# A change to a kernel

A Trainium2 kernel in Tile for eight cores. Each change is traced through the code before it is run; then its result is given, and at the end why.

## The inputs

From the reference program:

~~~python
kernel_name = 'mk_flamingo_gated_d1_seqx_r4_957b65'
~~~

The reference program's inputs, by name, type and shape, before any split over the cores:

~~~text
x: bfloat16 [4, 512, 512]
ctx_2048: bfloat16 [4, 1601, 512]
g_xattn: bfloat16 [1]
g_ffn: bfloat16 [1]
L0_xattn_q_w: bfloat16 [512, 512]
L0_xattn_q_b: bfloat16 [512]
L0_xattn_k_w: bfloat16 [512, 512]
L0_xattn_k_b: bfloat16 [512]
L0_xattn_v_w: bfloat16 [512, 512]
L0_xattn_v_b: bfloat16 [512]
L0_xattn_k_img_w: bfloat16 [512, 512]
L0_xattn_k_img_b: bfloat16 [512]
L0_xattn_v_img_w: bfloat16 [512, 512]
L0_xattn_v_img_b: bfloat16 [512]
L0_xattn_o_w: bfloat16 [512, 512]
L0_xattn_o_b: bfloat16 [512]
L0_xattn_norm_q_w: bfloat16 [512]
L0_xattn_norm_k_w: bfloat16 [512]
L0_xattn_norm_k_img_w: bfloat16 [512]
L0_ffn_w_gate: bfloat16 [512, 8]
L0_ffn_w_gate_up: bfloat16 [8, 512, 512]
L0_ffn_w_down: bfloat16 [8, 256, 512]
L0_ffn_w_sh_gate_up: bfloat16 [512, 2048]
L0_ffn_w_sh_down: bfloat16 [1024, 512]
~~~

## The kernel

This version passes the check below. Lines that stand in the diff are not repeated here, as marked.

~~~python
import concourse.bass as bass
import concourse.tile as tile
from concourse import mybir
from concourse.libnrt import PhysicalAddress, get_dma_mask_from_physical
from concourse.masks import make_identity
from contextlib import ExitStack
F32 = mybir.dt.float32
BF = mybir.dt.bfloat16
AF = mybir.ActivationFunctionType
OP = mybir.AluOpType
H = 512
NH = 16
HD = 32
IMG = 257
TXTH = 672
QC = 128
NC = 2
E = 8
LIM = 76.0
NBO = 7
def input_shard_spec():
    return {
        "x": (("core_a", "core_b"), "hbm", None),
        "ctx_2048": (("core_a", "core_b"), None, None),
    }
def kernel(tc, ins, outs):
    nc = tc.nc
    out = outs[0]
    with ExitStack() as st:
# ... lines 30 to 53 stand in the diff
        ctx = ins["ctx_2048"][0]
        cn_ = pc.tile([128, 8, H], BF, name="cn", tag="big0")
        cn = cn_[:, 0:NBO, :]
        ident = pc.tile([128, 128], BF, name="ident")
        make_identity(nc, ident[:])
        nc.vector.memset(cn[:, NBO - 1, :], 0.0)
        wnat = {}
        def load_w(name, eng):
            nat = pc.tile([128, 4, 512], BF, name="wnat", tag=f"wgu{7 - len(wnat)}")
            eng.dma_start(out=nat[:], in_=ins[name][:, :].rearrange("(o p) c -> p o c", p=128))
            wnat[name] = nat
        names = ["L0_xattn_norm_k_w", "L0_xattn_k_b", "L0_xattn_norm_q_w", "L0_xattn_norm_k_img_w",
                 "L0_xattn_k_img_b", "L0_xattn_v_b", "L0_xattn_v_img_b"]
        NKW, KB, NQW, NKIW, KIB, VB, VIB = range(7)
        vrow = pc.tile([8, H], BF, name="vrow")
        gt = pc.tile([128, 2], BF, name="gt")
        qb_bc = pc.tile([128, H], BF, name="qb_bc")
        ob_bc = pc.tile([128, H], BF, name="ob_bc")
        xs = pc.tile([128, NC, H], BF, name="xs")
        for i, n in enumerate(names):
            nc.scalar.dma_start(out=vrow[i:i + 1, :], in_=ins[n][:].unsqueeze(0))
        nc.scalar.dma_start(out=qb_bc[:], in_=ins["L0_xattn_q_b"][:].partition_broadcast(128))
        nc.scalar.dma_start(out=xs[:], in_=ins["x"][0].rearrange("(t p) c -> p t c", p=128))
        load_w("L0_xattn_k_w", nc.sync)
        nc.sync.dma_start(out=cn[:, 1:6, :], in_=ctx[bass.ds(par * TXTH + IMG, 640), :].rearrange("(b p) c -> p b c", p=128))
        nc.sync.dma_start(out=cn[0:32, 6, :], in_=ctx[bass.ds(par * TXTH + IMG + 640, 32), :])
        load_w("L0_xattn_q_w", nc.sync)
        nc.sync.dma_start(out=cn[64:65, 6, :], in_=ctx[256:257, :])
        nc.sync.dma_start(out=cn[:, 0, :], in_=ctx[bass.ds(par * 128, 128), :])
        load_w("L0_xattn_v_w", nc.sync)
        load_w("L0_xattn_k_img_w", nc.sync)
        load_w("L0_xattn_v_img_w", nc.sync)
        load_w("L0_xattn_o_w", nc.sync)
        nc.gpsimd.dma_start(out=gt[:, 0:1], in_=ins["g_xattn"][:].partition_broadcast(128))
        nc.gpsimd.dma_start(out=gt[:, 1:2], in_=ins["g_ffn"][:].partition_broadcast(128))
# ... lines 89 to 97 stand in the diff
            for j in range(4):
                nc.gpsimd.memset(hs[j * 32:(j + 1) * 32, oc, oc * 4 + j:oc * 4 + j + 1], 1.0)
        V = pc.tile([128, NBO + 1, NH, 33], BF, name="V")
        nc.gpsimd.memset(V[:, 0:6, :, 32:33], 1.0)
        nc.gpsimd.memset(V[:, 6:8, :, :], 0.0)
        nc.gpsimd.memset(V[0:64, 6, :, 32:33], 1.0)
        nc.gpsimd.memset(V[64:65, 7, :, 32:33], 1.0)
        iota = pc.tile([128, E], F32, name="iota")
        nc.gpsimd.iota(iota[:], [[1, E]], base=0, channel_multiplier=0, allow_small_or_imprecise_dtypes=True)
        kk = pc.tile([128, 8, NH], F32, name="kk")
        nc.vector.memset(kk[:, 6:8, :], 0.0)
        sq_ = pc.tile([128, 4, 896], BF, name="sq", tag="big2")
        sq = sq_[:, :, 0:840]
        nc.vector.memset(sq[:, :, 800:840], 0.0)
        ssk = pc.tile([128, 8], F32, name="ssk")
        nc.vector.memset(ssk[:], 1.0)
        nlk = pc.tile([128, 1], F32, name="nlk")
        nc.vector.memset(nlk[:], 0.0)
        nlq = pc.tile([128, 1], F32, name="nlq")
        nc.vector.memset(nlq[:], 0.0)
        tg = pc.tile([128, NC], F32, name="tg")
        nc.scalar.activation(tg[:], gt[:], AF.Tanh)
        cnt = [0]
        def evict(out_, in_):
            cnt[0] += 1
            if cnt[0] % 2 == 0:
                nc.vector.tensor_copy(out_, in_)
            else:
                nc.scalar.copy(out_, in_)
# ... lines 127 to 140 stand in the diff
        def layernorm(dst, src):
            stats = small.tile([128, 6], F32, name="stats", tag="stats")
            nc.vector.bn_stats(stats[:], src)
            mv = small.tile([128, 2], F32, name="mv", tag="mv")
            nc.vector.bn_aggr(mv[:], stats[:])
            ve = small.tile([128, 1], F32, name="ve", tag="ve")
            nc.vector.tensor_scalar_add(ve[:], mv[:, 1:2], 1e-5)
            rs = small.tile([128, 1], F32, name="rs", tag="rs")
            rsqrt(rs[:], ve[:])
# ... lines 150 to 159 stand in the diff
        qsm = pc.tile([128, 4], F32, name="qsm")
        vbs = pc.tile([128, 4], F32, name="vbs")
        cT = pc.tile([128, 4, 1024], BF, name="cT", tag="big1")
        qss = pc.tile([128, NC, NH], F32, name="qss")
        def ctx_t(b):
            rows = 65 if b == 6 else 128
            t = tp_tile()
            for cc in range(4):
                nc.tensor.transpose(t[:, cc * 128:cc * 128 + rows], cn[0:rows, b, cc * 128:(cc + 1) * 128], ident[0:rows, 0:rows])
            evict(cT[:, :, b * 128:b * 128 + rows], t[:, 0:512].rearrange("p (c k) -> p c k", c=4)[:, :, 0:rows])
        def vectors():
            t = tp_tile()
            for oc in range(4):
# ... lines 173 to 189 stand in the diff
                for cc in range(4):
                    nc.tensor.matmul(kp[:, oc:oc + 1], w[:, cc, oc * 128:(oc + 1) * 128], cT[:, cc, 832:833],
# ... lines 192 to 199 stand in the diff
            for i, b in enumerate(blks):
                c0, rows = {6: (768, 32), 7: (768, 65)}.get(b, (b * 128, 128))
                for oc in range(4):
                    nc.tensor.matmul(ssp[0:rows, i * 16:(i + 1) * 16], sq[:, oc, c0:c0 + rows], hs[:, oc, :],
                                     start=first, stop=i == len(blks) - 1 and oc == 3, skip_group_check=True)
                    first = False
            parts, c0 = [], blks[0]
            n = len(blks) - 1
            parts.append((slice(0, 128), slice(c0, c0 + n), ssp[:, 0:n * 16].rearrange("p (b h) -> p b h", h=NH)))
            lr = slice(0, 32) if blks[-1] == 6 else slice(64, 65)
# ... lines 210 to 220 stand in the diff
            if i == 0:
                nc.vector.reduce_max(nrm[:, 0, :], kk[:].rearrange("p b h -> p h b"), axis=mybir.AxisListType.X)
            t = tp_tile()
            nc.tensor.transpose(t[0:NH, 0:128], nrm[:, i, :], ident[:])
            nc.vector.reduce_max(dst[0:NH, :], t[0:NH, 0:128], axis=mybir.AxisListType.X)
        def x_t(c):
            xn = small.tile([128, H], BF, name="xn", tag="xn")
            layernorm(xn[:], xs[:, c, :])
            t = tp_tile()
            for cc in range(4):
                nc.tensor.transpose(t[:, cc * 128:(cc + 1) * 128], xn[:, cc * 128:(cc + 1) * 128], ident[:])
            xnT = small.tile([128, 4, QC], BF, name="xnT", tag="aT")
            evict(xnT[:], t[:, 0:512].rearrange("p (c k) -> p c k", c=4))
            return xnT
# ... lines 235 to 243 stand in the diff
            nc.vector.tensor_scalar_add(ss[:], ss[:], 512e-6)
            rq = small.tile([128, 1], F32, name="rq", tag="rq")
            rsqrt(rq[:], ss[:])
            qn = small.tile([128, H], BF, name="qn", tag="attn")
            nc.vector.tensor_scalar_mul(qn[:], qf[:], rq[:])
            return qn
        def q_t(c, qn):
# ... lines 251 to 265 stand in the diff
            for oc in range(4):
                nc.tensor.matmul(qs_ps[:, 0:NH], sqq[:, oc, :], hs[:, oc, :], start=oc == 0, stop=oc == 3)
            nc.vector.tensor_copy(qss[:, c, :], qs_ps[:, 0:NH])
        def vproj(b, w):
            vp = pp_tile()
            n = 32 if b == 6 else 128
            for cc in range(4):
                nc.tensor.matmul(vp[0:n, :], cT[:, cc, b * 128:b * 128 + n], w[:, cc, :], start=cc == 0, stop=cc == 3)
            evict(V[0:n, b, :, 0:32], vp[0:n, :].rearrange("p (h d) -> p h d", h=NH))
        def vlone(w):
            vp = pp_tile()
# ... lines 277 to 291 stand in the diff
                self.acc, self.fresh, self.queue = {}, {}, []
            def unit(self, kind, g):
                bank, slot = self.banks(kind, g)
                if bank not in self.acc:
# ... lines 296 to 318 stand in the diff
        att0 = Attention(0, lambda kind, g: divmod(kind * 4 + g, 3), 3)
        with tc.manual_schedule(engines={mybir.EngineType.PE}):
            wkT = transpose_w("L0_xattn_k_w")
# ... lines 322 to 361 stand in the diff
                lambda: qsums(0, qT[0]),
                lambda: qsums(1, qT[1]),
# ... lines 364 to 383 stand in the diff
                pa_ = PhysicalAddress.from_phys(me ^ 1)
# ... lines 385 to 399 stand in the diff
        wg = pc.tile([128, 4, E], BF, name="wg")
        nc.sync.dma_start(out=wg[:], in_=ins["L0_ffn_w_gate"][:, :].rearrange("(c p) e -> p c e", p=128))
        nc.sync.dma_start(out=wsg[:], in_=ins["L0_ffn_w_sh_gate_up"][:, :].rearrange("(c p) f -> p c f", p=128))
        nc.sync.dma_start(out=wsd[:], in_=ins["L0_ffn_w_sh_down"][:, :].rearrange("(c p) f -> p c f", p=128))
        wgu = []
        for e in range(E):
            w = pc.tile([128, 4, 512], BF, name=f"wgu{e}", tag=f"wgu{e}")
            nc.sync.dma_start(out=w[:], in_=ins["L0_ffn_w_gate_up"][e].rearrange("(c p) f -> p c f", p=128))
            nc.sync.dma_start(out=wdn[:, e], in_=ins["L0_ffn_w_down"][e].rearrange("(c p) f -> p c f", p=128))
            wgu.append(w)
        def head_t(attn, aT, g):
            t = tb()
            nc.tensor.transpose(t[:, 0:128], attn[:, g * 128:(g + 1) * 128], ident[:])
# ... lines 413 to 424 stand in the diff
                nc.vector.reciprocal(rc[:, 0:n], att0.acc[i][:, 0:n, :, 32:33])
                nc.vector.tensor_tensor(tmp[:, i * 3:i * 3 + n], att0.acc[i][:, 0:n, :, 0:32], rc[:, 0:n].broadcast_to([128, n, 4, HD]), OP.mult)
            attn = small.tile([128, H], BF, name="attn", tag="attn")
            nc.vector.tensor_add(attn[:].rearrange("p (g h d) -> p g h d", g=4, h=4), tmp[:, 0:4], tmp[:, 4:8])
            aT = small.tile([128, 4, QC], BF, name="aT", tag="aT")
            for g in range(4):
                head_t(attn, aT, g)
            return aT
        def attention1():
            attn = small.tile([128, H], BF, name="attn", tag="attn")
# ... lines 435 to 442 stand in the diff
                head_t(attn, aT, g)
            return aT
        def attention_safe(c):
            aT = small.tile([128, 4, QC], BF, name="aT", tag="aT")
            attn = small.tile([128, H], BF, name="attn", tag="attn")
# ... lines 448 to 459 stand in the diff
                    t = tb()
                    for j in range(4):
                        nc.tensor.transpose(t[:, j * 128:(j + 1) * 128], mr[:, j * 128:(j + 1) * 128], ident[:])
                    mq = small.tile([128, 4], F32, name="mq", tag="ls")
                    nc.vector.reduce_max(mq[:], t[:, 0:512].rearrange("p (j k) -> p j k", j=4), axis=mybir.AxisListType.X)
                    mb = small.tile([128, 4], BF, name="mb", tag="comb")
                    nc.vector.tensor_copy(mb[:], mq[:])
                    bc = sp()
                    for j in range(4):
                        nc.tensor.matmul(bc[:, j * 128:(j + 1) * 128], mb[:, j:j + 1].broadcast_to([128, 128]), ident[:], start=True, stop=True)
# ... lines 470 to 487 stand in the diff
                head_t(attn, aT, g)
            return aT
# ... lines 490 to 496 stand in the diff
            o = sp()
            for cc in range(4):
                nc.tensor.matmul(o[:], aT[:, cc, :], woT[:, cc, :], start=cc == 0, stop=cc == 3)
            xb = small.tile([128, H], F32, name="xb", tag="xb")
            nc.vector.scalar_tensor_tensor(xb[:], ob_bc[:], tg[:, 0:1], xs[:, c], OP.mult, OP.add)
            x1 = small.tile([128, H], F32, name="x1", tag="x1")
            nc.vector.scalar_tensor_tensor(x1[:], o[:], tg[:, 0:1], xb[:], OP.mult, OP.add)
            hn = small.tile([128, H], BF, name="hn", tag="xn")
            layernorm(hn[:], x1[:])
            t = tb()
            for cc in range(4):
                nc.tensor.transpose(t[:, cc * 128:(cc + 1) * 128], hn[:, cc * 128:(cc + 1) * 128], ident[:])
            hT = small.tile([128, 4, QC], BF, name="hT", tag="hT")
            nc.vector.tensor_copy(hT[:], t[:, 0:512].rearrange("p (c k) -> p c k", c=4))
            lg = sp()
            for cc in range(4):
                nc.tensor.matmul(lg[:, 0:E], hT[:, cc, :], wg[:, cc, :], start=cc == 0, stop=cc == 3)
            ls = small.tile([128, E], F32, name="ls", tag="ls")
            nc.vector.tensor_copy(ls[:], lg[:, 0:E])
            mx = small.tile([128, E], F32, name="mx", tag="mx")
            mi = small.tile([128, E], mybir.dt.uint32, name="mi", tag="mi")
            nc.vector.max_with_indices(mx[:], mi[:], ls[:])
            mf = small.tile([128, 2], F32, name="mf", tag="mf")
            nc.vector.tensor_copy(mf[:], mi[:, 0:2])
            d = small.tile([128, 1], F32, name="d", tag="d")
            nc.vector.tensor_sub(d[:], mx[:, 0:1], mx[:, 1:2])
            w12 = small.tile([128, 2], F32, name="w12", tag="w12")
            nc.scalar.activation(w12[:, 0:1], d[:], AF.Tanh, scale=0.5)
            nc.vector.tensor_scalar(w12[:, 1:2], w12[:, 0:1], -0.25, 0.25, OP.mult, OP.add)
            nc.vector.tensor_scalar(w12[:, 0:1], w12[:, 0:1], 0.25, 0.25, OP.mult, OP.add)
            cb = small.tile([128, 2, E], F32, name="cb", tag="cb")
            for i in range(2):
                nc.vector.tensor_scalar(cb[:, i], iota[:], mf[:, i:i + 1], w12[:, i:i + 1], OP.is_equal, OP.mult)
            comb = small.tile([128, E], BF, name="comb", tag="comb")
            nc.vector.tensor_add(comb[:], cb[:, 0], cb[:, 1])
            wb = small.tile([128, E, QC], BF, name="wb", tag="wb")
            for half in range(2):
                wp = sp()
                for e in range(4):
                    nc.tensor.matmul(wp[:, e * 128:(e + 1) * 128], comb[:, half * 4 + e:half * 4 + e + 1].broadcast_to([128, 128]), ident[:],
                                     start=True, stop=True)
                nc.vector.tensor_copy(wb[:, half * 4:half * 4 + 4, :], wp[:].rearrange("p (e k) -> p e k", e=4))
            return x1, hT, wb
        units = [("s", i) for i in range(4)] + [("e", e) for e in range(E)]
# ... lines 541 to 547 stand in the diff
                            lhsT = wgu[i][:, cc, fc * 128:(fc + 1) * 128]
                        else:
                            f0 = (fc // 2) * 1024 + (i * 2 + fc % 2) * 128
                            lhsT = wsg[:, cc, f0:f0 + 128]
                        nc.tensor.matmul(gu[:, fc * QC:(fc + 1) * QC], lhsT, hT[:, cc, :], start=cc == 0, stop=cc == 3, skip_group_check=True)
                th = fpool.tile([128, 2 * QC], F32, name="th", tag="th")
                nc.scalar.activation(th[:], gu[:, 0:2 * QC], AF.Tanh, scale=0.5)
                sg = fpool.tile([128, 2 * QC], F32, name="sg", tag="sg")
                nc.vector.scalar_tensor_tensor(sg[:], th[:], 1.0, gu[:, 0:2 * QC], OP.add, OP.mult)
                act = fpool.tile([128, 2, QC], BF, name="act", tag="act")
                if kd == "e":
                    a0 = fpool.tile([128, 2, QC], BF, name="a0", tag="a0")
                    nc.vector.tensor_mul(a0[:].rearrange("p f q -> p (f q)"), gu[:, 2 * QC:], sg[:])
                    nc.vector.tensor_tensor(act[:], a0[:], wb[:, i:i + 1, :].broadcast_to([128, 2, QC]), OP.mult)
                else:
                    nc.vector.scalar_tensor_tensor(act[:].rearrange("p f q -> p (f q)"), sg[:], 0.5, gu[:, 2 * QC:], OP.mult, OP.mult)
                for fc in range(2):
                    wd = wdn[:, i, fc, :] if kd == "e" else wsd[:, i * 2 + fc, :]
                    nc.tensor.matmul(facc[:], act[:, fc, :], wd, start=ui == 0 and fc == 0, stop=ui == len(units) - 1 and fc == 1)
                yield
            mine = small.tile([128, H], BF, name="mine", tag="mine")
            nc.vector.scalar_tensor_tensor(mine[:], facc[:], tg[:, 1:2], x1[:], OP.mult, OP.add)
            return mine
        ov = out[:, :, :].rearrange("b s h -> (b s) h").rearrange("(r t p) h -> p r t h", r=8, p=128)
        def gather(c, mine, extra=False):
            every = pc.tile([128, 8, H], BF, name=f"every{c}", tag=f"big{c}")
            with tc.collective(replica_groups=groups, shared_outs=[every[:]] + ([nallq[:]] if extra else []), sems=2 if extra else 1) as cc_:
                if extra:
                    cc_.remote_dma_broadcast_einops(nallq[:], nlq[:], remote_sem=cc_.sems[1], repeat="R p f -> S p R f")
                cc_.remote_dma_broadcast_einops(every[:], mine[:], remote_sem=cc_.sems[0], repeat="R p f -> S p R f")
                if extra:
                    cc_.wait_inc(cc_.sems[1], 16, acquire=[nallq[:]])
                cc_.wait_inc(cc_.sems[0], 16, acquire=[every[:]])
            nc.sync.dma_start(out=ov[:, :, c], in_=every[:])
        def run(gen):
            try:
                while True:
                    next(gen)
            except StopIteration as stop:
                return stop.value
        a0 = attention0_rest()
        second = attention1()
        ch0 = chain(0, a0)
        first = ffn(0, *ch0)
        step = 0
        while True:
            try:
                next(second)
            except StopIteration as stop:
# ... lines 597 to 603 stand in the diff
        bnd = pc.tile([128, 2], F32, name="bnd")
        nc.vector.reduce_max(bnd[:, 0:1], nallk[:, :, 0], axis=mybir.AxisListType.X)
        nc.vector.reduce_max(bnd[:, 1:2], nallq[:, :, 0], axis=mybir.AxisListType.X)
        bprod = pc.tile([128, 1], BF, name="bprod")
        nc.vector.tensor_mul(bprod[:], bnd[:, 0:1], bnd[:, 1:2])
        t = tb()
        nc.tensor.transpose(t[0:1, 0:128], bprod[:], ident[:])
        bmax = pc.tile([1, 1], F32, name="bmax")
        nc.vector.reduce_max(bmax[:], t[0:1, 0:128], axis=mybir.AxisListType.X)
        flag = pc.tile([1, 1], mybir.dt.int32, name="flag")
        nc.vector.tensor_scalar(flag[:], bmax[:], LIM * LIM, None, OP.is_gt)
        m1 = run(ffn(1, *ch1))
        gather(1, m1)
        unsafe = nc.values_load(flag[0:1, 0:1], min_val=0, max_val=1)
        with tc.If(unsafe != 0):
            for c in range(NC):
                a = attention_safe(c)
                gather(c, run(ffn(c, *chain(c, a))))
~~~

## The check

Each version is built for the chip and then run in the instruction-level simulator with its race detector on. The run must end, and the outputs must be finite and agree with the reference within bounds. A version can fail by a data race, a semaphore race, a deadlock, NaN or inf, wrong values, a read of memory that it has not written, or a refusal by the build. The simulator fills memory that was never written with NaN and refuses most reads of bytes that still belong to an earlier tile. Tile gives a tile its slot at its first write; tiles of one tag take their slots in the order in which the code first writes them, while other ready work may be reordered; a deadlock over slots is found when the kernel is built.

## Change 1, to the kernel above

~~~diff
--- before.py
+++ after.py
@@ -30,24 +30,33 @@
         pc = st.enter_context(tc.tile_pool(name="const", bufs=1))
         wtp = st.enter_context(tc.tile_pool(name="wtp", bufs=3))
         small = st.enter_context(tc.tile_pool(name="small", bufs=2))
-        ppool = st.enter_context(tc.tile_pool(name="pp", bufs=6))
+        ppool = st.enter_context(tc.tile_pool(name="pp", bufs=4))
         fpool = st.enter_context(tc.tile_pool(name="ff", bufs=2))
-        ps = st.enter_context(tc.tile_pool(name="ps", bufs=4, space=bass.MemoryType.PSUM))
+        ps = st.enter_context(tc.tile_pool(name="ps", bufs=2, space=bass.MemoryType.PSUM))
         pa = st.enter_context(tc.tile_pool(name="pa", bufs=1, space=bass.MemoryType.PSUM))
+        half = []
+        def s_half():
+            if not half:
+                t = ps.tile([128, 2, 512], F32, name="s", tag="s")
+                half.extend([t[:, 1], t[:, 0]])
+            return half.pop()
+        cctr = [0]
         def sp():
-            return ps.tile([128, 512], F32, name="s", tag="s")
+            cctr[0] += 1
+            return pa.tile([128, 512], F32, name="gu", tag=f"acc{1 + cctr[0] % 2}")
         def tb():
-            return ps.tile([128, 1024], BF, name="tb", tag="s")
+            cctr[0] += 1
+            return pa.tile([128, 1024], BF, name="tb", tag=f"acc{1 + cctr[0] % 2}")
         tctr = [0]
-        slots = [(ps, "s"), (pa, "acc0"), (ps, "s"), (pa, "acc1"), (ps, "s"), (pa, "acc2"), (ps, "s"), (pa, "facc")]
+        slots = ["s", "acc0", "s", "acc1", "s", "acc2", "s", "facc"]
+        def pp_tile():
+            tag = slots[tctr[0] % len(slots)]
+            tctr[0] += 1
+            if tag == "s":
+                return s_half()
+            return pa.tile([128, 512], F32, name="pp", tag=tag)[:]
         def tp_tile():
-            pool, tag = slots[tctr[0] % len(slots)]
-            tctr[0] += 1
-            return pool.tile([128, 1024], BF, name="tb", tag=tag)
-        def pp_tile():
-            pool, tag = slots[tctr[0] % len(slots)]
-            tctr[0] += 1
-            return pool.tile([128, 512], F32, name="pp", tag=tag)
+            return pp_tile().bitcast(BF)
         pid = nc.sync.partition_id()
         par = pid % 2
         groups = [list(range(8))]
@@ -89,9 +98,10 @@
         nc.gpsimd.dma_start(out=ob_bc[:], in_=ins["L0_xattn_o_b"][:].partition_broadcast(128))
         negh = pc.tile([128, 16], F32, name="negh")
         nc.vector.memset(negh[:], -0.5)
-        qbd = [pc.tile([128, 4, 4 * QC], BF, name=f"qbd{c}") for c in range(NC)]
-        for c in range(NC):
-            nc.gpsimd.memset(qbd[c][:], 0.0)
+        qbt = [pc.tile([128, 4, 4 * QC], BF, name=f"qbt{c}") for c in range(NC)]
+        qbi = [pc.tile([128, 4, 4 * QC], BF, name=f"qbi{c}") for c in range(NC)]
+        for t_ in qbt + qbi:
+            nc.gpsimd.memset(t_[:], 0.0)
         hs = pc.tile([128, 4, NH], BF, name="hs")
         nc.gpsimd.memset(hs[:], 0.0)
         for oc in range(4):
@@ -127,14 +137,14 @@
         def transpose_w(name):
             nat = wnat[name]
             wT = wtp.tile([128, 4, H], BF, name="wT", tag="wT")
-            for half in range(2):
+            for hf in range(2):
                 t = tp_tile()
-                tv = t[:].rearrange("p (c o k) -> p c o k", c=2, o=4)
+                tv = t.rearrange("p (c o k) -> p c o k", c=2, o=4)
                 for cc in range(2):
                     for oc in range(4):
-                        c0 = (half * 2 + cc) * 128
+                        c0 = (hf * 2 + cc) * 128
                         nc.tensor.transpose(tv[:, cc, oc], nat[:, oc, c0:c0 + 128], ident[:])
-                evict(wT[:, half * 2:half * 2 + 2, :], t[:].rearrange("p (c o) -> p c o", c=2))
+                evict(wT[:, hf * 2:hf * 2 + 2, :], t.rearrange("p (c o) -> p c o", c=2))
             return wT
         def rsqrt(out_, in_, p0=0):
             nc.gpsimd.tensor_tensor(out_, in_, negh[p0:p0 + in_.shape[0], 0:in_.shape[-1]], op=OP.pow)
@@ -150,10 +160,15 @@
             nc.vector.tensor_scalar(dst, src, mv[:, 0:1], rs[:], OP.subtract, OP.mult)
         kT = pc.tile([128, 4, 800], BF, name="kT")
         nc.vector.memset(kk[:, 0:6, :], 0.0)
-        kM = pc.tile([128, 4, 66], BF, name="kM")
-        rk = pc.tile([128, 8], F32, name="rk")
-        rkp = pc.tile([128, 8], F32, name="rkp")
+        kMt = pc.tile([128, 4, 66], BF, name="kMt")
+        kMi = pc.tile([128, 4, 66], BF, name="kMi")
+        nc.gpsimd.memset(kMt[:], 0.0)
+        nc.gpsimd.memset(kMi[:], 0.0)
+        ones = pc.tile([128, 128], BF, name="ones")
+        nc.gpsimd.memset(ones[:], 1.0)
         rk2 = pc.tile([128, 8], F32, name="rk2")
+        qst = pc.tile([128, 4], F32, name="qst")
+        qsi = pc.tile([128, 4], F32, name="qsi")
         nrm = pc.tile([128, 2, NH], BF, name="nrm")
         vcol = pc.tile([128, 4, 8], F32, name="vcol")
         qsc = pc.tile([128, 4], F32, name="qsc")
@@ -173,17 +188,29 @@
                 nc.tensor.transpose(t[:, oc * 8:oc * 8 + 7], vrow[0:7, oc * 128:(oc + 1) * 128], ident[0:7, 0:7])
             nc.vector.tensor_copy(vcol[:, :, 0:7], t[:, 0:32].rearrange("p (o v) -> p o v", v=8)[:, :, 0:7])
             nc.vector.tensor_scalar_mul(qsc[:], vcol[:, :, NQW], float(512.0 / (32.0 ** 0.5)))
+            nc.vector.tensor_mul(qst[:], qsc[:], vcol[:, :, NKW])
+            nc.vector.tensor_mul(qsi[:], qsc[:], vcol[:, :, NKIW])
             nc.vector.tensor_max(qsm[:], vcol[:, :, NKW], vcol[:, :, NKIW])
             nc.vector.scalar_tensor_tensor(qsm[:], vcol[:, :, NKW], -1.0, qsm[:], OP.mult, OP.max)
             nc.vector.scalar_tensor_tensor(qsm[:], vcol[:, :, NKIW], -1.0, qsm[:], OP.mult, OP.max)
+            nc.vector.tensor_mul(qsm[:], qsm[:], qsc[:])
             nc.vector.tensor_add(vbs[:], vcol[:, :, VB], vcol[:, :, VIB])
-        def kproj(w, bi, wi, oc, c0, n):
-            kp = pp_tile()
-            for cc in range(4):
-                nc.tensor.matmul(kp[:, 0:n], w[:, cc, oc * 128:(oc + 1) * 128], cT[:, cc, c0:c0 + n], start=cc == 0, stop=cc == 3)
-            bias = vcol[:, oc, bi:bi + 1]
-            nc.scalar.activation(sq[:, oc, c0:c0 + n], kp[:, 0:n], AF.Square, bias=bias)
-            nc.vector.tensor_scalar(kT[:, oc, c0:c0 + n], kp[:, 0:n], bias, vcol[:, oc, wi:wi + 1], OP.add, OP.mult)
+        def key_scale(c0, n):
+            ss = pp_tile()
+            for oc in range(4):
+                nc.tensor.matmul(ss[:, 0:n], ones[:], sq[:, oc, c0:c0 + n], start=oc == 0, stop=oc == 3)
+            se = small.tile([128, 336], F32, name="se", tag="se")
+            nc.vector.tensor_scalar_add(se[:, 0:n], ss[:, 0:n], 512e-6)
+            rkb = small.tile([128, 336], F32, name="rkb", tag="rkb")
+            nc.gpsimd.tensor_tensor(rkb[:, 0:n], se[:, 0:n], negh[:, 0:1].broadcast_to([128, n]), op=OP.pow)
+            return rkb
+        def kproj(w, bi, oc, c0, n, kp):
+            for cc in range(4):
+                nc.tensor.matmul(kp, w[:, cc, oc * 128:(oc + 1) * 128], cT[:, cc, c0:c0 + n], start=cc == 0, stop=cc == 3, skip_group_check=True)
+            nc.scalar.activation(sq[:, oc, c0:c0 + n], kp, AF.Square, bias=vcol[:, oc, bi:bi + 1])
+        def kstore(bi, kps, rkb, c0, n):
+            for oc in range(4):
+                nc.vector.scalar_tensor_tensor(kT[:, oc, c0:c0 + n], kps[oc], vcol[:, oc, bi:bi + 1], rkb[:, 0:n], OP.add, OP.mult)
         def klone(w):
             kp = pp_tile()
             for oc in range(4):
@@ -192,8 +219,11 @@
                                      start=cc == 0, stop=cc == 3, skip_group_check=True)
             kb = small.tile([128, 4], F32, name="kb", tag="mq")
             nc.vector.tensor_add(kb[:], kp[:, 0:4], vcol[:, :, KIB])
-            nc.vector.tensor_mul(kM[:, :, 64], kb[:], vcol[:, :, NKIW])
             nc.vector.tensor_mul(sq[:, :, 832], kb[:], kb[:])
+            return kb
+        def klone_store(kb):
+            rkb = key_scale(832, 1)
+            nc.vector.tensor_scalar_mul(kMi[:, :, 64], kb[:], rkb[:, 0:1])
         def ksums(blks):
             ssp = pp_tile()
             first = True
@@ -210,11 +240,8 @@
             parts.append((lr, slice(blks[-1], blks[-1] + 1), ssp[lr, n * 16:(n + 1) * 16].rearrange("p (b h) -> p b h", h=NH)))
             for r, cs, src in parts:
                 nc.vector.reduce_sum(ssk[r, cs], src, axis=mybir.AxisListType.X)
-            for r, cs, src in parts:
                 nc.vector.tensor_scalar_add(ssk[r, cs], ssk[r, cs], 512e-6)
-                rsqrt(rk[r, cs], ssk[r, cs], r.start)
-            for r, cs, src in parts:
-                nc.vector.tensor_mul(rk2[r, cs], rk[r, cs], rk[r, cs])
+                nc.vector.reciprocal(rk2[r, cs], ssk[r, cs])
                 w = cs.stop - cs.start
                 nc.vector.tensor_tensor(kk[r, cs, :], src, rk2[r, cs].unsqueeze(2).broadcast_to([r.stop - r.start, w, NH]), OP.mult)
         def norm_max(i, dst):
@@ -235,9 +262,9 @@
         def qproj(c, xnT, wqT):
             q_ps = pp_tile()
             for cc in range(4):
-                nc.tensor.matmul(q_ps[:], xnT[:, cc, :], wqT[:, cc, :], start=cc == 0, stop=cc == 3)
+                nc.tensor.matmul(q_ps, xnT[:, cc, :], wqT[:, cc, :], start=cc == 0, stop=cc == 3)
             qf = small.tile([128, H], F32, name="qf", tag="xb")
-            nc.vector.tensor_add(qf[:], q_ps[:], qb_bc[:])
+            nc.vector.tensor_add(qf[:], q_ps, qb_bc[:])
             ss = small.tile([128, 1], F32, name="ss", tag="ss")
             junk = small.tile([128, H], BF, name="junk", tag="xn")
             nc.scalar.activation(junk[:], qf[:], AF.Square, accum_out=ss[:])
@@ -251,15 +278,17 @@
             t = tp_tile()
             for oc in range(4):
                 nc.tensor.transpose(t[:, oc * 128:(oc + 1) * 128], qn[:, oc * 128:(oc + 1) * 128], ident[:])
-            qT = small.tile([128, 4, QC], BF, name="qT", tag="hT")
-            nc.vector.tensor_tensor(qT[:], t[:, 0:512].rearrange("p (o k) -> p o k", o=4), qsc[:].unsqueeze(2).broadcast_to([128, 4, QC]), OP.mult)
-            for j in range(4):
-                sl = slice(j * 32, (j + 1) * 32)
-                nc.vector.tensor_copy(qbd[c][sl, :, j * QC:(j + 1) * QC], qT[sl])
-            return qT
-        def qsums(c, qT):
-            qw = small.tile([128, 4, QC], F32, name="qw", tag="x1")
-            nc.vector.tensor_tensor(qw[:], qT[:], qsm[:].unsqueeze(2).broadcast_to([128, 4, QC]), OP.mult)
+            tv = t[:, 0:512].rearrange("p (o k) -> p o k", o=4)
+            for qb, w, eng in ((qbt, qst, nc.vector), (qbi, qsi, nc.gpsimd)):
+                qT = small.tile([128, 4, QC], BF, name="qT", tag="hT")
+                nc.vector.tensor_tensor(qT[:], tv, w[:].unsqueeze(2).broadcast_to([128, 4, QC]), OP.mult)
+                for j in range(4):
+                    sl = slice(j * 32, (j + 1) * 32)
+                    eng.tensor_copy(qb[c][sl, :, j * QC:(j + 1) * QC], qT[sl])
+            qw = small.tile([128, 4, QC], BF, name="qw", tag="qw")
+            nc.vector.tensor_tensor(qw[:], tv, qsm[:].unsqueeze(2).broadcast_to([128, 4, QC]), OP.mult)
+            return qw
+        def qsums(c, qw):
             sqq = small.tile([128, 4, QC], BF, name="sqq", tag="wb")
             nc.scalar.activation(sqq[:], qw[:], AF.Square)
             qs_ps = pp_tile()
@@ -277,15 +306,16 @@
             for cc in range(4):
                 nc.tensor.matmul(vp[0:65, :], cT[:, cc, 768:833], w[:, cc, :], start=cc == 0, stop=cc == 3)
             nc.scalar.copy(V[64:65, 7, :, 0:32], vp[64:65, :].rearrange("p (h d) -> p h d", h=NH))
-        for t_ in (rk, rkp):
-            nc.vector.memset(t_[:], 1.0)
         kTp = pc.tile([128, 4, 800], BF, name="kTp")
         Vp = pc.tile([128, NBO, NH, 33], BF, name="Vp")
-        rkm = pc.tile([128, 1], F32, name="rkm")
-        own = {b: (kT, [(V, b, int(b == 0))], rk[:, b:b + 1], 128, b) for b in range(6)}
-        partner = {b: (kTp, [(Vp, b, int(b == 0))], rkp[:, b:b + 1], 128, b) for b in range(6)}
-        mixed = (kM, [(V, 6, 0), (V, 7, 1)], rkm[0:65, :], 65, 0)
+        own = {b: ([(kT, qbt if b else qbi)], [(V, b, int(b == 0))], 128, b) for b in range(6)}
+        partner = {b: ([(kTp, qbt if b else qbi)], [(Vp, b, int(b == 0))], 128, b) for b in range(6)}
+        mixed = ([(kMt, qbt), (kMi, qbi)], [(V, 6, 0), (V, 7, 1)], 65, 0)
         blocks = list(own.values()) + list(partner.values()) + [mixed]
+        def scores(dst, blk, g, c):
+            ks, vl, rows, b = blk
+            for i, (kt, qb) in enumerate(ks):
+                nc.tensor.matmul(dst, kt[:, g, b * 128:b * 128 + rows], qb[c][:, g, :], start=i == 0, stop=i == len(ks) - 1)
         class Attention:
             def __init__(self, c, banks, lag):
                 self.c, self.banks, self.lag = c, banks, lag
@@ -296,23 +326,29 @@
                     self.acc[bank] = pa.tile([128, 3, 4, 33], F32, name="acc", tag=f"acc{bank % 3}")
                     self.fresh[bank] = True
                 return bank, self.acc[bank][:, slot]
-            def step(self, blk, g, last=False):
-                kt, vl, sc, rows, b = blk
-                sc_ps = sp()
-                nc.tensor.matmul(sc_ps[0:rows, :], kt[:, g, b * 128:b * 128 + rows], qbd[self.c][:, g, :], start=True, stop=True)
-                P = ppool.tile([128, 4 * QC], BF, name="P", tag="P")
-                nc.scalar.activation(P[0:rows, :], sc_ps[0:rows, :], AF.Exp, scale=sc)
-                self.queue.append((P, vl, rows, g, last))
+            def step(self, todo, last=False):
+                rows = todo[0][0][2]
+                if len(todo) == 2:
+                    sc_ps = ps.tile([128, 2, 512], F32, name="s", tag="s")
+                else:
+                    sc_ps = s_half().unsqueeze(1)
+                n = len(todo)
+                for i, (blk, g) in enumerate(todo):
+                    scores(sc_ps[0:rows, i], blk, g, self.c)
+                P = ppool.tile([128, 2, 4 * QC], BF, name="P", tag="P")
+                nc.scalar.activation(P[0:rows, 0:n], sc_ps[0:rows, 0:n], AF.Exp)
+                self.queue.append((P, todo, last))
                 if len(self.queue) > self.lag:
                     self.pv()
             def pv(self):
-                P, vl, rows, g, last = self.queue.pop(0)
-                for vt, vb, kind in vl:
-                    bank, acc = self.unit(kind, g)
-                    for j in range(4):
-                        nc.tensor.matmul(acc[:, j, :], P[0:rows, j * QC:(j + 1) * QC], vt[0:rows, vb, g * 4 + j, :],
-                                         start=self.fresh[bank], stop=last, skip_group_check=True)
-                        self.fresh[bank] = False
+                P, todo, last = self.queue.pop(0)
+                for i, ((ks, vl, rows, b), g) in enumerate(todo):
+                    for vt, vb, kind in vl:
+                        bank, acc = self.unit(kind, g)
+                        for j in range(4):
+                            nc.tensor.matmul(acc[:, j, :], P[0:rows, i, j * QC:(j + 1) * QC], vt[0:rows, vb, g * 4 + j, :],
+                                             start=self.fresh[bank], stop=last, skip_group_check=True)
+                            self.fresh[bank] = False
             def flush(self):
                 while self.queue:
                     self.pv()
@@ -322,40 +358,64 @@
             for b in [1, 2, 3, 4, 5, 6]:
                 ctx_t(b)
             vectors()
-            for c0 in (128, 464):
-                for oc in range(4):
-                    kproj(wkT, KB, NKW, oc, c0, 336)
+            half.clear()
+            tctr[0] = 0
+            kA = [pp_tile()[:, 0:336] for _ in range(4)]
+            for oc in range(4):
+                kproj(wkT, KB, oc, 128, 336, kA[oc])
+            kB = []
+            for oc in range(2):
+                kB.append(pp_tile()[:, 0:336])
+                kproj(wkT, KB, oc, 464, 336, kB[oc])
+            rkb = key_scale(128, 336)
+            kstore(KB, kA, rkb, 128, 336)
+            for oc in range(2, 4):
+                kB.append(pp_tile()[:, 0:336])
+                kproj(wkT, KB, oc, 464, 336, kB[oc])
             wqT = transpose_w("L0_xattn_q_w")
+            rkb = key_scale(464, 336)
+            kstore(KB, kB, rkb, 464, 336)
             xnT = [x_t(0), None]
             qn = [qproj(0, xnT[0], wqT), None]
-            ksums([1, 2, 3, 4, 5, 6])
+            wvT = transpose_w("L0_xattn_v_w")
             xnT[1] = x_t(1)
-            wvT = transpose_w("L0_xattn_v_w")
             ctx_t(0)
+            qT = [None, None]
+            vproj(1, wvT)
+            qT[0] = q_t(0, qn[0])
             qn[1] = qproj(1, xnT[1], wqT)
-            qT = [None, None]
-            qT[0] = q_t(0, qn[0])
-            vproj(1, wvT)
-            slots[:] = [(pa, "facc"), (ps, "s")]
+            vproj(2, wvT)
+            slots[:] = ["facc", "s"]
             hold = {}
             def late_t(key, name):
                 hold[key] = transpose_w(name)
             def late_q(c):
                 qT[c] = q_t(c, qn[c])
+            def late_ki():
+                kp = pp_tile()
+                hold["kp"] = [kp[:, oc * 128:(oc + 1) * 128] for oc in range(4)]
+                for oc in range(4):
+                    kproj(hold["ki"], KIB, oc, 0, 128, hold["kp"][oc])
+            def late_ks():
+                rkb = key_scale(0, 128)
+                kstore(KIB, hold["kp"], rkb, 0, 128)
+            def late_kl():
+                hold["kb"] = klone(hold["ki"])
             fill = [
+                lambda: vproj(3, wvT),
                 lambda: late_t("ki", "L0_xattn_k_img_w"),
-                lambda: vproj(2, wvT),
-                lambda: [kproj(hold["ki"], KIB, NKIW, oc, 0, 128) for oc in (0, 1)],
-                lambda: [kproj(hold["ki"], KIB, NKIW, oc, 0, 128) for oc in (2, 3)],
-                lambda: klone(hold["ki"]),
-                lambda: vproj(3, wvT),
-                lambda: ksums([0, 7]),
                 lambda: vproj(4, wvT),
+                late_ki,
+                late_ks,
                 lambda: late_t("vi", "L0_xattn_v_img_w"),
                 lambda: vproj(5, wvT),
+                late_kl,
                 lambda: vproj(6, wvT),
+                lambda: klone_store(hold["kb"]),
                 lambda: vproj(0, hold["vi"]),
                 lambda: vlone(hold["vi"]),
+                lambda: ksums([1, 2, 3, 4, 5, 6]),
+                lambda: ksums([0, 7]),
                 lambda: norm_max(0, nlk),
                 lambda: late_q(1),
                 lambda: late_t("o", "L0_xattn_o_w"),
@@ -364,20 +424,19 @@
             ]
             for b in (1, 2, 3, 4, 5, 0):
                 for g in range(4):
-                    att0.step(own[b], g)
+                    att0.step([(own[b], g)])
                     if fill:
                         fill.pop(0)()
             nc.vector.tensor_max(nrm[:, 1, :], qss[:, 0, :], qss[:, 1, :])
             norm_max(1, nlq)
             woT = hold["o"]
-        nc.vector.tensor_copy(kM[:, :, 0:32], kT[:, :, 768:800])
+        nc.vector.tensor_copy(kMt[:, :, 0:32], kT[:, :, 768:800])
         nallk = pc.tile([128, 8, 1], F32, name="nallk")
         nallq = pc.tile([128, 8, 1], F32, name="nallq")
-        with tc.collective(replica_groups=groups, shared_outs=[kTp[:], Vp[:], rkp[:], nallk[:]], sems=4) as cc_:
+        with tc.collective(replica_groups=groups, shared_outs=[kTp[:], Vp[:], nallk[:]], sems=3) as cc_:
             pairs = [
                 (0, kTp[:].rearrange("p b k -> p (b k)"), kT[:].rearrange("p b k -> p (b k)")),
-                (1, rkp[:], rk[:]),
-                (2, Vp[:].rearrange("p b h d -> p (b h d)"), V[:, 0:NBO].rearrange("p b h d -> p (b h d)")),
+                (1, Vp[:].rearrange("p b h d -> p (b h d)"), V[:, 0:NBO].rearrange("p b h d -> p (b h d)")),
             ]
             for arm in tc.SwitchCoreId([mybir.EngineType.Pool], n=128):
                 me = int(arm) % 128
@@ -385,15 +444,12 @@
                 mask = get_dma_mask_from_physical(me, me ^ 1)
                 for i, dst, src in pairs:
                     cc_.remote_dma(dst, src, remote_sem=cc_.sems[i], pid=pa_.pnc, routing_id=pa_.rid, dma_engine_mask=mask)
-            cc_.remote_dma_broadcast_einops(nallk[:], nlk[:], remote_sem=cc_.sems[3], repeat="R p f -> S p R f")
-            cc_.wait_inc(cc_.sems[3], 16, acquire=[nallk[:]])
-            for (i, dst, src), tl in zip(pairs, (kTp, rkp, Vp)):
+            cc_.remote_dma_broadcast_einops(nallk[:], nlk[:], remote_sem=cc_.sems[2], repeat="R p f -> S p R f")
+            cc_.wait_inc(cc_.sems[2], 16, acquire=[nallk[:]])
+            for (i, dst, src), tl in zip(pairs, (kTp, Vp)):
                 cc_.wait_inc(cc_.sems[i], 16, acquire=[tl[:]])
-        nc.vector.tensor_copy(kM[:, :, 32:64], kTp[:, :, 768:800])
+        nc.vector.tensor_copy(kMt[:, :, 32:64], kTp[:, :, 768:800])
         nc.vector.tensor_copy(V[32:64, 6, :, :], Vp[0:32, 6, :, :])
-        nc.vector.tensor_copy(rkm[0:32, :], rk[0:32, 6:7])
-        nc.vector.tensor_copy(rkm[32:64, :], rkp[0:32, 6:7])
-        nc.vector.tensor_copy(rkm[64:65, :], rk[64:65, 7:8])
         wdn = pc.tile([128, E, 2, 512], BF, name="wdn")
         wsg = pc.tile([128, 4, 2048], BF, name="wsg")
         wsd = pc.tile([128, 8, 512], BF, name="wsd")
@@ -413,12 +469,12 @@
             nc.vector.tensor_scalar_add(aT[:, g, :], t[:, 0:128], vbs[:, g:g + 1])
         def attention0_rest():
             for b in (1, 2, 3, 4, 5, 0):
-                for g in range(4):
-                    att0.step(partner[b], g)
-            for g in range(4):
-                att0.step(mixed, g, last=True)
+                for g in (0, 2):
+                    att0.step([(partner[b], g), (partner[b], g + 1)])
+            for g in (0, 2):
+                att0.step([(mixed, g), (mixed, g + 1)], last=True)
             att0.flush()
-            tmp = pc.tile([128, 9, 4, HD], F32, name="tmp9", tag="tmp9")
+            tmp = pc.tile([128, 9, 4, HD], F32, name="tmp9", tag="big2")
             for i in range(3):
                 n = 3 if i < 2 else 2
                 rc = small.tile([128, 3, 4, 1], F32, name="rc", tag="rc")
@@ -435,8 +491,8 @@
             aT = small.tile([128, 4, QC], BF, name="aT", tag="aT")
             att = Attention(1, lambda kind, g: (3 * g, kind), 2)
             for g in range(4):
-                for i, blk in enumerate(blocks):
-                    att.step(blk, g, last=i == len(blocks) - 1)
+                for i in range(0, len(blocks), 2):
+                    att.step([(blk, g) for blk in blocks[i:i + 2]], last=i == len(blocks) - 1)
                     yield
                 att.flush()
                 normalise(attn, att.acc[3 * g], g)
@@ -448,12 +504,13 @@
             for g in range(4):
                 m = pc.tile([128, 2, 512], F32, name="m", tag="big2")
                 nc.vector.memset(m[:], -3.0e38)
-                for bi, (kt, vl, sc, rows, b) in enumerate(blocks):
-                    s = sp()
-                    nc.tensor.matmul(s[0:rows, :], kt[:, g, b * 128:b * 128 + rows], qbd[c][:, g, :], start=True, stop=True)
+                for blk in blocks:
+                    vl, rows = blk[1], blk[2]
+                    s = s_half()
+                    scores(s[0:rows, :], blk, g, c)
                     parts = [(slice(0, 64), 0), (slice(64, 65), 1)] if len(vl) == 2 else [(slice(0, 128), vl[0][2])]
                     for sl, kind in parts:
-                        nc.vector.scalar_tensor_tensor(m[sl, kind, :], s[sl, :], sc[sl], m[sl, kind, :], OP.mult, OP.max)
+                        nc.vector.tensor_tensor(m[sl, kind, :], s[sl, :], m[sl, kind, :], OP.max)
                 for kind in range(2):
                     mr = ppool.tile([128, 512], BF, name="mr", tag="P")
                     nc.vector.tensor_copy(mr[:], m[:, kind, :])
@@ -470,18 +527,19 @@
                     nc.vector.tensor_copy(m[:, kind, :], bc[:])
                 acc = pa.tile([128, 3, 4, 33], F32, name="acc", tag="acc0")
                 first = True
-                for bi, (kt, vl, sc, rows, b) in enumerate(blocks):
-                    s = sp()
-                    nc.tensor.matmul(s[0:rows, :], kt[:, g, b * 128:b * 128 + rows], qbd[c][:, g, :], start=True, stop=True)
-                    P = ppool.tile([128, 4 * QC], BF, name="P", tag="P")
+                for bi, blk in enumerate(blocks):
+                    vl, rows = blk[1], blk[2]
+                    s = s_half()
+                    scores(s[0:rows, :], blk, g, c)
+                    P = ppool.tile([128, 2, 4 * QC], BF, name="P", tag="P")
                     sh = small.tile([128, 512], F32, name="sh", tag="xb")
                     parts = [(slice(0, 64), 0), (slice(64, 65), 1)] if len(vl) == 2 else [(slice(0, 128), vl[0][2])]
                     for sl, kind in parts:
-                        nc.vector.scalar_tensor_tensor(sh[sl, :], s[sl, :], sc[sl], m[sl, kind, :], OP.mult, OP.subtract)
-                    nc.scalar.activation(P[0:rows, :], sh[0:rows, :], AF.Exp)
+                        nc.vector.tensor_tensor(sh[sl, :], s[sl, :], m[sl, kind, :], OP.subtract)
+                    nc.scalar.activation(P[0:rows, 0], sh[0:rows, :], AF.Exp)
                     for j in range(4):
                         for vt, vb, kind in vl:
-                            nc.tensor.matmul(acc[:, kind, j, :], P[0:rows, j * QC:(j + 1) * QC], vt[0:rows, vb, g * 4 + j, :],
+                            nc.tensor.matmul(acc[:, kind, j, :], P[0:rows, 0, j * QC:(j + 1) * QC], vt[0:rows, vb, g * 4 + j, :],
                                              start=first, stop=bi == len(blocks) - 1, skip_group_check=True)
                             first = False
                 normalise(attn, acc, g)
@@ -490,7 +548,7 @@
         def normalise(attn, acc, g):
             rc = small.tile([128, 3, 4, 1], F32, name="rc", tag="rc")
             nc.vector.reciprocal(rc[:, 0:2], acc[:, 0:2, :, 32:33])
-            tmp = pc.tile([128, 2, 4, HD], F32, name="tmp", tag="tmp9")
+            tmp = pc.tile([128, 2, 4, HD], F32, name="tmp", tag="big2")
             nc.vector.tensor_tensor(tmp[:], acc[:, 0:2, :, 0:32], rc[:, 0:2].broadcast_to([128, 2, 4, HD]), OP.mult)
             nc.vector.tensor_add(attn[:, g * 128:(g + 1) * 128].rearrange("p (h d) -> p h d", h=4), tmp[:, 0], tmp[:, 1])
         def chain(c, aT):
@@ -541,7 +599,7 @@
         def ffn(c, x1, hT, wb):
             facc = pa.tile([128, 512], F32, name="facc", tag="facc")
             for ui, (kd, i) in enumerate(units):
-                gu = pa.tile([128, 512], F32, name="gu", tag=f"acc{1 + ui % 2}")
+                gu = sp()
                 for fc in range(4):
                     for cc in range(4):
                         if kd == "e":
@@ -597,7 +655,7 @@
                 a1 = stop.value
                 break
             step += 1
-            if step % 6 == 0:
+            if step % 3 == 0:
                 next(first)
         ch1 = chain(1, a1)
         gather(0, run(first), extra=True)
~~~

### Trace

1. Hunks in order.
 - Pools: `pp` goes 6 to 4 bufs. `ps` goes 4 to 2, with tiles `[128, 2, 512]` F32. `s_half` hands out halves. `sp`/`tb` move to tags `acc1`/`acc2`. `slots` becomes a list of tags, and `tp_tile` is a bitcast `pp_tile`.
 - `qbd` becomes `qbt` and `qbi`. `transpose_w` takes APs.
 - `kM`, `rk`, `rkp` become `kMt`, `kMi`, `ones`, `qst`, `qsi`; `qsm` is multiplied by `qsc`.
 - `key_scale`, `kproj`, `kstore`, `klone_store` put the key norm into `kT` and `kMi`.
 - `ksums` uses `reciprocal`. `q_t` writes two operands and returns `qw`.
 - Block tuples, `scores` and `Attention` take one or two blocks per step.
 - The prologue and `fill` are reordered.
 - The collective drops `rkp` and goes to 3 semaphores. `rkm` goes.
 - `tmp9` moves to `big2`. `attention_safe` is adapted. `gu = sp()`, and `step % 3`.

2. PSUM space. An `s` tile is 2*512*4 = 4096 B, two banks; two of them take four banks. `acc0`, `acc1`, `acc2`, `facc` take one each. Total 8 banks, exactly what the Trainium skill's PSUM page gives. Each matmul output stays inside one half, thus one bank.

3. SBUF space, rounding small tiles to 32 B.
 - const: big0 8192, ident 256, wgu 32768, vrow/qb_bc/ob_bc 3072, xs 2048, qbt+qbi 16384, V 8448, big2 7168, kT+kTp 12800, kMt+kMi 1088, ones 256, big1 8192, Vp 7392, wdn+wsg+wsd 40960, kk 512, the rest about 1150. Sum about 150,690.
 - wtp 12,288.
 - small: about 15,552 per buffer including se 1344, rkb 1344 and qw 1024; twice that is 31,104.
 - pp 4*2048 = 8192. ff 6144.
 - Total about 208,420 B against about 208 KiB. It fits by some 4.5 KB; the removed `tmp9` (4608 B) is what leaves the room.

4. Do the prologue's held PSUM tiles lock up? After `half.clear()` and `tctr[0] = 0`, the tags by index are:
 - kA: 0 s (t1 half 0), 1 acc0, 2 s (t1 half 1), 3 acc1.
 - kB0: 4 s (t2 half 0). kB1: 5 acc2. `key_scale`: 6 s (t2 half 1). Then `kstore` frees kA.
 - kB2: 7 facc. kB3: 8 s (t3 half 0), which needs t1's slot. t1's last reader is the `kstore` already issued, and its inputs need only indices 0 to 6.
 - wqT: 9 acc0 (freed), 10 s (t3 half 1). The second `key_scale`: 11 acc1 (freed). `kstore` then frees t2, acc2, facc and t3.
 - `x_t(0)`: 12 s takes t2's slot. No wait points forward in PE order.

5. The fill phase. The prologue ends at index 21 (`vproj(2)`, acc2). Uses of `s` at 0, 2, ..., 20 are 11, so one half is left over. With `["facc", "s"]`, even indices are facc: vproj(3) 22 facc, ki 23/24, vproj(4) 25 s, `late_ki` 26 facc, `late_ks` 27 s, vi 28 facc. `kp` is held across one attention step on facc; `key_scale` between takes `s`, and the next facc user comes after `kstore`. It closes. Interleaved `att0.step` halves are consumed by their `Exp` at once.

6. Parity of halves at the end: the fill uses `s` at 23, 25, ..., 43, which is 11; steps are 24; the last `norm_max` is 44 facc. 11 + 11 + 24 = 46, even, so no half crosses into `attention0_rest`. `attention1` takes one half per g for the lone `mixed`, so a tile stays held from g=0 to g=1, and again from 2 to 3. The six paired tiles between cycle through the other slot, each freed by its `Exp`. Four uses are even, so nothing leaks into the `If`, where 26 uses per g are even too.

7. P slots: lag 3 holds three queued tiles when the next is written; that makes four, and `bufs=4`. At step k the slot of P(k-4) was popped by `pv` at step k-1. This closes exactly, without slack. In `attention1`, lag 2 needs three.

8. Accumulator tags. Do `sp`/`tb` steal acc1 or acc2 from `att0.acc`? `slots[:] = ["facc", "s"]` stops their use before the first `pv` at step 4. The first `tb` is in `head_t`, after all three banks are read into `tmp`. Attention 1 uses bank `3 * g`, so `% 3` gives acc0 only. In `chain` and `ffn`, each `sp`/`tb` tile is consumed before the next but one. `attention_safe` keeps acc in acc0 too.

9. Tag `big2`: `sq` is last read by `ksums`, before `tmp9`. In `attention_safe`, is `m` alive when `normalise` writes `tmp`? The last read of `m` is the `OP.subtract` line, before `normalise`. The order m, tmp, m, tmp closes.

10. Key arithmetic. `key_scale` multiplies `ones` by sq over four oc, giving the sum of 512 squares in every partition; adding 512e-6 and pow -0.5 gives the old `rk`. `kstore` computes (k + bias) * rkb. The weight moves to q: `qst` = qsc*NKW, `qsi` = qsc*NKIW. Blocks 1 to 5 use `qbt`, block 0 `qbi`. `mixed` sums `kMt*qbt + kMi*qbi`; column 64 of kMt and columns 0:64 of kMi are memset zero, so each row gets one term. The scale disappears from `Exp`. The product is the same.

11. Writers before readers. `kMi[:, :, 64]` comes from `klone_store`, after `late_kl`; its `sq[:, :, 832]` is written in `klone`. `kT` block 0 is stored at fill 5, read from step 21. `vproj(0)` is at fill 11, before block 0's `pv`. `kMt[32:64]` comes from `kTp` after the wait. Both `ksums` precede `norm_max(0)`; `ksums([0, 7])` reads sq 768:833, with 800:832 memset and 832 written.

12. Bound: rk2 = 1/(ss + 512e-6) equals rk squared. `qsm` now includes `qsc`, while `qw` reads unscaled q; the squared sum is unchanged, sign of qsc included.

13. Operand legality. GpSimd gets no PSUM operand: `se`, `negh`, `rkb`, `qT`, `qbi`, among others, are in SBUF. The skill's PSUM page allows VectorE one PSUM tensor input: `kstore` has `kps[oc]` and SBUF `rkb`; the `m` and `sh` lines have one PSUM input. Paired `Exp` reads `[rows, 2, 512]`, two banks in one instruction, which the advanced-details page allows on trn2. `.bitcast(BF)` on a 512-wide F32 AP must give 1024 columns; its body is not printed, and the layouts used assume that.

14. `late_ki` opens four groups in one bank one after the other, each finished before the next start. `start` clears bits, not data, so earlier columns survive. Scores in `mixed` use start then stop on one destination.

15. The collective: sems 0 kTp, 1 Vp, 2 nallk; three waits of 16, zip of two pairs with `(kTp, Vp)`. No printed read of `rkp` or `rkm` remains.

16. `attention1` yields 4*7 = 28 times, so `step % 3` advances ffn 9 times out of its 12 units; no early `StopIteration`.

17. Weighing: no fault stands. The riskiest accesses are the held PSUM tiles of the k projection on in-order PE, closed by `kstore(KB, kA, rkb, 128, 336)` before kB3 asks for t1's slot. Residual risk lies in SBUF margin and the bitcast. The forecast is a pass.

Verdict before the run: it passes the check (chance of passing: 80 in 100).

### Result

The version passed the check.

## Why change 1 passed

A near version deadlocked:

~~~text
concourse.bass_interp.DeadlockException: Deadlock detected!
Tile s_374 (needed by I-375, InstMatmult from kernel.py::201) is waiting for a slot of tag 's' (without tag= or offset=, a tile's tag is its name) of pool 'ps' (bufs=2); all of that tag's slots are held by s_297, s_342.
Tile wgu2_1209 (needed by I-1210, InstDMACopy from kernel.py::461) is waiting for a slot of tag 'wgu2' (without tag= or offset=, a tile's tag is its name) of pool 'const' (bufs=1); all of that tag's slots are held by wnat_152.
[cut]
~~~

From that version to this one:

~~~diff
--- before.py
+++ after.py
@@ -359,4 +359,6 @@
                 ctx_t(b)
             vectors()
+            half.clear()
+            tctr[0] = 0
             kA = [pp_tile()[:, 0:336] for _ in range(4)]
             for oc in range(4):
@@ -405,6 +407,6 @@
                 lambda: vproj(4, wvT),
                 late_ki,
+                late_ks,
                 lambda: late_t("vi", "L0_xattn_v_img_w"),
-                late_ks,
                 lambda: vproj(5, wvT),
                 late_kl,
~~~

The change was likeliest to break in the prologue, where projection outputs stay in PSUM until a `key_scale` further down the in-order PE stream releases them. Two lines, `half.clear()` and `tctr[0] = 0`, fix which tags they hold.

With them, the second `key_scale` is index 11, `acc1`, which `kstore(KB, kA, rkb, 128, 336)` has already freed.

Without them, `transpose_w`, six `ctx_t` and `vectors` leave `tctr` at 9 and one half over. Then:
- `kB[1]` (index 14) sits in one `s` tile, `kB[2]` (16) in the next.
- The second `key_scale` is index 20, again `s`, and needs a third tile.
- Both slots are released only by `kstore(KB, kB, rkb, 464, 336)`, which needs that same `key_scale`.

The message fits: `s_374`, needed by a matmul, waits on `s_297` and `s_342` (likely those two tiles). The wait of `wgu2_1209` on `wnat_152` is likely downstream: the o weight's transpose comes later.

The move of `late_ks` goes with the reset. With it `kp` is in `facc`, and the old order would make the `"vi"` transpose want `facc` at index 28 before `late_ks` frees it (not run).

Rule, from the message: a tile waits while all its tag's slots are held.

On a chip. No chip run of this version is shown, and a pass in the simulator leaves that open.

The trace in hindsight. The forecast was right. Step 4 decided it: it numbered the tags from the reset and put the second `key_scale` on freed `acc1`. Step 5 closed the other hold, with `kp` in `facc` until `late_ks` at 27, before the `"vi"` transpose takes 28.

Recounted: 22 prologue uses, 11 of them `s`; 46 halves in all; 28 yields with 9 advances of `ffn`; 208,420 B within a few bytes. 

Step 17 names kB3 on t1's slot as the risk, while the near version broke at the second `key_scale`, which step 4 had also closed.

Step 13 rested on the unprinted `bitcast`; the pass settles that, and the SBUF margin of step 3, for the build and the simulator.

To carry over. When PSUM tiles are held across later PE work and a counter deals out their tags, number every allocation from the counter's real starting value. Check that the matmul which leads to their release never needs a slot they hold.
